# A change to a kernel

A Trainium2 kernel in raw Bass. Each change is traced through the code before it is run; then its result is given, and at the end why.

## The inputs

The reference program's inputs, by name, type and shape:

~~~text
x: float32 [16, 256, 256]
ctx_1024: float32 [16, 256, 256]
L0_attn_A_log: float32 [256, 16]
L0_attn_W_delta: float32 [256, 64]
L0_attn_W_dt: float32 [64, 256]
L0_attn_b_dt: float32 [256]
L0_attn_W_B: float32 [256, 16]
L0_attn_W_C: float32 [256, 16]
L0_attn_D: float32 [256]
L0_ffn_gate_kernel: float32 [256, 64]
L0_ffn_w0: float32 [64, 256, 512]
L0_ffn_w1: float32 [64, 256, 512]
L0_ffn_wo: float32 [64, 512, 256]
~~~

## The kernel

This version passes the check below. Parts that the changes do not touch are left out, as marked.

~~~python
from contextlib import ExitStack
import concourse.bass as bass
from concourse import mybir
ALU = mybir.AluOpType
ACT = mybir.ActivationFunctionType
AX_X = mybir.AxisListType.X
F32 = mybir.dt.float32
F16 = mybir.dt.float16
BF16 = mybir.dt.bfloat16
I32 = mybir.dt.int32
U32 = mybir.dt.uint32
P = 128
B, L, D = 16, 256, 256
N = 16
R = 64
E, F = 64, 512
DC = D // P
FC = F // P
TOK = B * L
TT = TOK // P
NP = B // 2
# ... lines 22 to 25 left out
DIRS = 2
# ... lines 27 to 32 left out
WALK = SEG * STEPS
assert WALK == (SEG - 1) * PITCH + ROWS
BLK = 4
# ... lines 36 to 38 left out
HALF = SEG * B
assert DIRS * SEG * B == P and DIRS * BLK * B == P
WRING = 4
RANKS = E - 1
WIDE = E // 2
ROOMS = ((0, 2, 1, 220, 20), (2, 14, 2, 190, 6), (16, 16, 2, 148, 2), (32, 32, 32, 128, 0))
ROOM = [top - step * (i // run) for _, n, run, top, step in ROOMS for i in range(n)]
def column(r):
    return 2 * r if r < WIDE else r + WIDE
LATE0 = column(RANKS)
# ... lines 49 to 55 stand in the diff
class Chip:
    pass
def run(K, *stages):
    for stage in stages:
        with ExitStack() as K.ctx:
            stage(K)
def settle(eng):
    eng.nop(nofuse=True)
# ... lines 64 to 112 left out
XR = 4
# ... lines 114 to 116 left out
def states(K):
    nc, sem = K.nc, K.sem
    BRING = CRING = 4
    URING, HRING, RING = 4, 3, 2
    WARM = 32
    with ExitStack() as c:
        sb = lambda name, shape, dt=F32: c.enter_context(nc.sbuf_tensor(name, shape, dt))
# ... lines 124 to 179 left out
        raw, set_up, da0, diag_ok = sem("st_raw"), sem("st_set_up"), sem("st_da0"), sem("st_diag_ok")
# ... lines 181 to 200 left out
        K.wave_in = sem("wave_in")
        constants = sem("st_constants")
        block = c.enter_context(nc.Block())
        slots = [(p, n) for p in range(-2, NP) for n in range(N)]
        LASTP = NP - 1
        real = lambda p: 0 <= p < NP
# ... lines 207 to 215 left out
        def dist_rows(b, z):
            at = (b * DIRS + z) * WALK
            return K.dist_dram[at:at + SEG * PITCH, :].rearrange("(s r) j -> r s j", r=PITCH)[0:ROWS, :, :]
        @block.sync
        def _(sp):
# ... lines 221 to 299 left out
        def _(pool):
# ... lines 301 to 305 left out
            nc.gpsimd.affine_select(out=mirror[:, :], in_=mirror[:, :], compare_op=ALU.not_equal, fill=1.0,
                                    base=1 - P, pattern=[[1, P]], channel_multiplier=1).then_inc(raw, 1)
            nc.gpsimd.affine_select(out=K.ident[:, :], in_=K.ident[:, :], compare_op=ALU.not_equal, fill=1.0, base=0,
                                    pattern=[[-1, P]], channel_multiplier=1).then_inc(raw, 1)
# ... lines 310 to 940 left out
def wave_constants(K, pool, done):
# ... lines 942 to 948 left out
    did(nc.gpsimd.affine_select(out=K.shift[:, :], in_=K.shift[:, :], compare_op=ALU.not_equal, fill=1.0, base=B,
                                pattern=[[-1, P]], channel_multiplier=1))
# ... lines 951 to 956 left out
def wave(K):
    nc, sem = K.nc, K.sem
    with ExitStack() as c:
        sb = lambda name, shape, dt=F32: c.enter_context(nc.sbuf_tensor(name, shape, dt))
        r = sb("wv_r", [P, STEPS + 1 + LAG, SW + 1])
        MR, CG = 8, 4
# ... lines 963 to 972 left out
        base = sb("wv_base", [P, 1])
# ... lines 974 to 984 left out
        met, turned, closing = sem("wv_met"), sem("wv_turned"), sem("wv_closing")
# ... lines 986 to 991 left out
        K.code_in = sem("code_in")
        block = c.enter_context(nc.Block())
        @block.gpsimd
        def _(pool):
# ... lines 996 to 1000 left out
            def from_row(t, row, fill):
                did(nc.gpsimd.affine_select(out=t, in_=t, compare_op=ALU.is_ge, fill=fill, base=-row, pattern=[[0, 1]],
                                            channel_multiplier=1))
# ... lines 1004 to 1019 left out
            imprecise = dict(allow_small_or_imprecise_dtypes=True)
            did(nc.gpsimd.memset(K.down[:, :], 0.0))
            did(nc.gpsimd.affine_select(out=K.down[:, :], in_=K.down[:, :], compare_op=ALU.not_equal, fill=1.0,
                                          base=-B, pattern=[[-1, P]], channel_multiplier=1))
# ... lines 1024 to 1033 left out
        def _(sp):
            for k in range(BLK):
                for s in range(SEG):
                    t0 = k * BR + s * LAG
                    sp.wait_ge(code_ok, 2 * ((t0 + BR + CG - 1) // CG))
                    for z in range(DIRS):
                        to, at = z * HALF + k * B, z * HALF + s * B
                        sp.dma_start(K.codes[to:to + B, s, :, :, :].rearrange("p i a j -> p (i a j)"),
                                     code[at:at + B, t0:t0 + BR, :, :].rearrange("p i a j -> p (i a j)")
                                     ).then_inc(K.code_in, 16)
            sp.wait_ge(K.code_in, 16 * BLK * SEG * DIRS)
        @block.vector
        def _(dve):
# ... lines 1047 to 1049 left out
            def code_left(g):
                t0, t1 = g * CG, min((g + 1) * CG, STEPS)
                at = t0 % MR
# ... lines 1053 to 1085 left out
            dve.wait_ge(turned, 1)
# ... lines 1087 to 1105 left out
        def _(act):
            def root(n):
                cols = slice(n * ROOTS * SW, min((n + 1) * ROOTS, STEPS) * SW)
                nc.scalar.activation(K.wave[:, cols], K.wave[:, cols], ACT.Sqrt).then_inc(roots, 1)
            root(0)
            root(1)
            for t in range(STEPS):
                if t % ROOTS == 0 and t + 2 * ROOTS < STEPS:
                    root(t // ROOTS + 2)
                act.wait_ge(e_mm, t + 1)
                nc.scalar.activation(r[:, t + LAG + 1, 0:1], e_ps[t % 4][:, 0:1], ACT.Identity,
                                     bias=K.edge_big[:, :]).then_inc(edge_ok, 1)
            act.wait_ge(met, SEG)
            nc.scalar.activation(minus[:, 1:1 + L], b_ps[:, 0:L], ACT.Copy, scale=-1.0).then_inc(turned, 1)
        @block.tensor
        def _(pe):
            for t in range(STEPS):
                pe.wait_ge(edge_ok, t + 1)
                pe.wait_ge(r_ok, t + 1)
                nc.tensor.matmul(e_ps[t % 4][:, 0:1], K.shift[:, :], r[:, t + 1, SW:SW + 1], start=True,
                                 stop=True).then_inc(e_mm, 1)
                s, late = divmod(t - (ROWS - 1), LAG)
                if s >= 0 and late == 0:
                    if s == 0:
                        pe.wait_ge(meeting, MEETING)
                    for z, into in ((0, f_ps), (1, b_ps)):
                        m = nc.tensor.matmul(into[:, s * SW:(s + 1) * SW], pick[:, z * SEG + s, :],
                                             r[:, t + 1, 1:SW + 1], start=True, stop=True)
                    m.then_inc(met, 1)
def trace_back(K):
    nc, sem = K.nc, K.sem
    with ExitStack() as c:
        sb = lambda name, shape, dt=F32: c.enter_context(nc.sbuf_tensor(name, shape, dt))
# ... lines 1139 to 1143 left out
        entry = sb("tb_entry", [P, 1])
        found = sb("tb_found", [P, 1])
        twice = sb("tb_twice", [P, 1])
        ex = sb("tb_ex", [P, BR])
        ex_i = sb("tb_ex_i", [P, BR], I32)
        hi_i = sb("tb_hi_i", [P, BR], I32)
# ... lines 1150 to 1156 stand in the diff
        up_ps = [c.enter_context(nc.psum_tensor(f"tb_up_ps{i}", [P, 512], F32)) for i in range(2)]
        ex_ps = [c.enter_context(nc.psum_tensor(f"tb_ex_ps{i}", [P, 512], F32)) for i in range(2)]
        rows = lambda g: K.codes[:, :, 2 * g:2 * g + 2, :, :].rearrange("p s i a j -> p i s a j")
# ... lines 1160 to 1163 left out
        set_up = sem("tb_set_up")
        cx_in = sem("tb_cx_in")
# ... lines 1166 to 1169 left out
        shifted = sem("tb_shifted")
        turned = sem("tb_turned")
        spread = sem("tb_spread")
# ... lines 1173 to 1208 stand in the diff
            def did(ins):
                n[0] += 1
                ins.then_inc(st, 1)
# ... lines 1212 to 1214 left out
            def shifted_twice(x):
                x = x[:, :]
                return bass.AP(x.tensor, x.offset + 1, [x.ap[0], (1, 2), (SW, SEG), (1, SW)])
# ... lines 1218 to 1231 left out
            for k in range(BLK - 1):
                dve.wait_ge(st, n[0])
                nc.vector.scalar_tensor_tensor(out=junk[0][:, :], in0=col[:, :], scalar=entry[:, :],
                                               in1=last[:, 2:2 + L], op0=ALU.is_equal, op1=ALU.mult,
                                               accum_out=found[:, :]).then_inc(gathered, 1)
# ... lines 1237 to 1241 left out
            for i in reversed(range(BR)):
# ... lines 1243 to 1246 left out
                did(nc.vector.tensor_tensor_reduce(out=junk[i % 2][:, :], in0=within[i % 2][:, :], in1=exits[:, i, :],
                                                   scale=1.0, scalar=0.0, op0=ALU.mult, op1=ALU.max,
                                                   accum_out=ex[:, i:i + 1]))
# ... lines 1250 to 1266 left out
            dve.wait_ge(turned, 1)
            for z in range(DIRS):
                for k in range(BLK):
                    q = k if z == 0 else BLK - 1 - k
                    at = slice((z * BLK + k) * B, (z * BLK + k + 1) * B)
# ... lines 1272 to 1274 left out
        def _(act):
            def take_up(g):
                act.wait_ge(up_mm, g + 1)
                nc.scalar.activation(ascent(g), up_ps[g % 2][:, :].rearrange("p (i s j) -> p i s j", i=2, j=SW),
                                     ACT.Relu, bias=K.less_one[:, :]).then_inc(up_ok, 1)
            def take_exits(g):
                act.wait_ge(ex_mm, g + 1)
                nc.scalar.activation(exits[:, 2 * g:2 * g + 2, :],
                                     ex_ps[g % 2][:, :].rearrange("p (i l) -> p i l", l=L),
                                     ACT.Relu).then_inc(exits_ok, 1)
            take_up(0)
            take_up(1)
            for g in range(PAIRS):
                take_exits(g)
                if g + 2 < PAIRS:
                    take_up(g + 2)
            act.wait_ge(turned, 2)
            for z in range(DIRS):
                for k in range(BLK):
                    q = k if z == 0 else BLK - 1 - k
                    at = slice((z * BLK + k) * B, (z * BLK + k + 1) * B)
                    m = nc.scalar.activation(K.lo[q * BR:(q + 1) * BR, z, :], lo_ps[0:BR, at], ACT.Copy)
            m.then_inc(spread, 1)
        @block.tensor
        def _(pe):
            def form_up(g):
                if g >= 2:
                    pe.wait_ge(up_ok, g - 1)
                nc.tensor.matmul(up_ps[g % 2][:, :], K.one16[:, :], leaving(g), start=True, stop=False)
                nc.tensor.matmul(up_ps[g % 2][:, :], K.one16[:, :], ascent(g), start=False, stop=True
                                 ).then_inc(up_mm, 1)
            def form_exits(g):
                pe.wait_ge(up_ok, g + 1)
                if g >= 2:
                    pe.wait_ge(exits_ok, g - 1)
                nc.tensor.matmul(ex_ps[g % 2][:, :], K.one16[:, :], K.below[:, :, :].rearrange("p i l -> p (i l)"),
                                 start=True, stop=False)
                nc.tensor.matmul(ex_ps[g % 2][:, :], K.one16[:, :], ascent(g), start=False, stop=False)
                nc.tensor.matmul(ex_ps[g % 2][:, :], K.exit16[:, :], leaving(g), start=False, stop=True
                                 ).then_inc(ex_mm, 1)
            form_up(0)
            form_up(1)
            for g in range(PAIRS):
                form_exits(g)
                if g + 2 < PAIRS:
                    form_up(g + 2)
            for k in range(BLK - 1):
                pe.wait_ge(gathered, k + 1)
                nc.tensor.matmul(s_ps[:, 0:1], shift[:, :], found[:, :], start=True, stop=True).then_inc(shifted, 1)
            for i in range(BR - 3):
                pe.wait_ge(st, LOOKING + 2 * i)
                for j in range(2):
                    nc.tensor.matmul(ex_ps[0][:, :], K.one16[:, :], K.below[:, :, :].rearrange("p i l -> p (i l)"),
                                     start=True, stop=True)
            pe.wait_ge(gathered, BLK)
            nc.tensor.transpose(hi_ps[0:BR, 0:P], hi[:, :], K.ident[:, :]).then_inc(turned, 1)
            nc.tensor.transpose(lo_ps[0:BR, 0:P], lo[:, :], K.ident[:, :]).then_inc(turned, 1)
def expand(K):
    nc, sem = K.nc, K.sem
    TABS, COUNTED, RANKED, ORDERED, TURNED, PLACED, LATE_FROM, LATE_OF = range(1, 9)
    ABOVE, LISTED, AT_RANK, ORDER, TABLE, MORE, SERVES = range(1, 8)
    with ExitStack() as c:
        sb = lambda name, shape, dt=F32: c.enter_context(nc.sbuf_tensor(name, shape, dt))
# ... lines 1338 to 1361 left out
        nth = sb("ex_nth", [P, TT, 2])
# ... lines 1363 to 1371 left out
        vacant = sb("ro_vacant", [P, L])
        listed = sb("ro_listed", [P, L])
        base = sb("ro_base", [P, 1])
        before = sb("ro_before", [P, E])
# ... lines 1376 to 1389 left out
        at = sb("ro_at", [E, LATE])
# ... lines 1391 to 1411 left out
        constant = sem("ex_constant")
# ... lines 1413 to 1417 left out
        hot_ok, sums_ok, rank_mm, picked_ok = (sem("ex_" + x) for x in ("hot_ok", "sums_ok", "rank_mm", "picked_ok"))
        xn_out = [sem(f"ex_xn_out{u}") for u in range(4)]
        st = sem("ex_steps")
# ... lines 1421 to 1427 stand in the diff
        def _(sp):
            for b in range(B):
                sp.wait_ge(xn_ok, b + 1)
                sp.dma_start(K.xn_dram[b * L:(b + 1) * L, :].rearrange("(t p) d -> p t d", p=P),
                             xn[b % 4][:, :, :]).then_inc(xn_out[b % 4], 16)
            sp.wait_ge(row_ok, ORDER)
            load_weights(K, sp, expert_at(K, sp, 0), 0)
            for u in range(4):
                sp.wait_ge(xn_out[u], 16 * (B // 4))
        @block.gpsimd
        def _(pool):
            imprecise = dict(allow_small_or_imprecise_dtypes=True)
# ... lines 1440 to 1448 left out
            def value(b):
                pool.wait_ge(hot_ok, b + 1)
                if b >= 3:
                    pool.wait_ge(list_mm, b - 2)
                hots, by_part = hot[b % 4][:, :, :, :], valued[b % 3]
                in_tile = K.in_tile[:, :].rearrange("p (t i e) -> p t i e", t=1, e=1).broadcast_to([P, 2, 2, E])
                tile_no = K.tile_no[:, 2 * b:2 * b + 2].rearrange("p (t i e) -> p t i e", i=1, e=1
                                                                  ).broadcast_to([P, 2, 2, E])
                nc.gpsimd.tensor_tensor(by_part[:, :, :, 0, :], hots, in_tile, ALU.mult)
                nc.gpsimd.tensor_tensor(by_part[:, :, :, 1, :], hots, tile_no, ALU.mult).then_inc(valued_ok, 1)
            def routing_constants():
                for r, n, run_, first, step in ROOMS:
                    nc.gpsimd.iota(room[:, r:r + n].rearrange("p (i a) -> p i a", a=run_),
                                   [[-step, n // run_], [0, run_]], base=first, channel_multiplier=0,
                                   **imprecise).then_inc(constant, 1)
                nc.gpsimd.memset(before[:, :], 1.0).then_inc(constant, 1)
                nc.gpsimd.memset(held[:, :], 0.0).then_inc(constant, 1)
                nc.gpsimd.memset(part[:, :], 1.0).then_inc(constant, 1)
                nc.gpsimd.iota(dump[:, :], [[1, L]], base=2 * TOK, channel_multiplier=L, **imprecise
                               ).then_inc(constant, 1)
                pool.wait_ge(constant, len(ROOMS) + 4)
                nc.gpsimd.affine_select(out=before[:, :], in_=before[:, :], compare_op=ALU.is_gt, fill=0.0,
                                        base=0, pattern=[[1, E]], channel_multiplier=-1).then_inc(constant, 1)
                nc.gpsimd.memset(one[:, :], 1.0).then_inc(constant, 1)
                nc.gpsimd.iota(number[:, :], [[1, 1]], base=0, channel_multiplier=1, **imprecise).then_inc(constant, 1)
                nc.gpsimd.iota(by_number[:, :], [[0, P]], base=0, channel_multiplier=1,
                               **imprecise).then_inc(constant, 1)
                lists = dict(compare_op=ALU.is_ge, base=E - 1, channel_multiplier=-1)
                nc.gpsimd.affine_select(out=part[:, :], in_=part[:, :], fill=2.0 * P, pattern=[[0, 1]],
                                        **lists).then_inc(constant, 1)
                nc.gpsimd.affine_select(out=dump[:, :], in_=dump[:, :], fill=0.0, pattern=[[0, L]],
                                        **lists).then_inc(constant, 1)
                nc.gpsimd.iota(base[:, :], [[1, 1]], base=0, channel_multiplier=CAP, **imprecise
                               ).then_inc(constant, 1)
                nc.gpsimd.iota(tie[:, :], [[-1, E]], base=E - 1, channel_multiplier=0, **imprecise
                               ).then_inc(constant, 1)
                nc.gpsimd.iota(my_tie[:, :], [[1, 1]], base=E - 1, channel_multiplier=-1,
                               **imprecise).then_inc(constant, 1)
                nc.gpsimd.iota(place[:, :], [[1, LATE]], base=0, channel_multiplier=0, **imprecise
                               ).then_inc(constant, 1)
# ... lines 1489 to 1503 stand in the diff
            for a, t, n in tiles_of(0):
                nc.gpsimd.indirect_dma_start(K.xg[0][0:n, a, :], None, K.xn_dram[:, :],
                                             bass.IndirectOffsetOnAxis(ap=K.table[0:n, t:t + 1], axis=0)
                                             ).then_inc(K.x_in[0], 16)
        @block.vector
        def _(dve):
# ... lines 1510 to 1584 left out
            def sum_up(b, t):
                dve.wait_ge(hot_ok, b + 1)
                if t:
                    dve.wait_ge(sums_ok, 2 * b + 1)
                elif b >= 1:
                    dve.wait_ge(sums_ok, 2 * b)
# ... lines 1591 to 1717 left out
        def _(act):
# ... lines 1719 to 1745 left out
            def added(b):
# ... lines 1747 to 1765 left out
        def _(pe):
# ... lines 1767 to 1794 left out
            def rank(b):
                pe.wait_ge(sums_ok, 2 * b + 1)
# ... lines 1797 to 1799 left out
                to = rank_ps[b % 2][:, 0:2, 0:E]
                nc.tensor.matmul(to, ones[:, :], prefix[:, ts, :], start=True, stop=False)
                nc.tensor.matmul(to, earlier[:, :], chosen[:, ts, :], start=False, stop=True).then_inc(rank_mm, 1)
# ... lines 1803 to 1827 left out
            pe.wait_ge(constant, ALL)
            nc.tensor.transpose(tab_ps[0:E, 0:P], room[:, :], K.ident[:, :]).then_inc(row_mm, 1)
            pe.wait_ge(sums_ok, TT)
            nc.tensor.matmul(my_count_ps, prefix[:, TT, :], ones[:, 0:1], start=True, stop=True)
            nc.tensor.matmul(count_row, ones[:, :], prefix[:, TT, :], start=True, stop=True).then_inc(row_mm, 1)
# ... lines 1833 to 1856 left out
def experts(K):
    nc, sem = K.nc, K.sem
    with ExitStack() as c:
        sb = lambda name, shape, dt=F32: c.enter_context(nc.sbuf_tensor(name, shape, dt))
        ps = lambda name, shape: c.enter_context(nc.psum_tensor(name, shape, F32))
        xg, x_in = K.xg, K.x_in
        o_sb = [sb(f"mo_o{u}", [P, 2, D]) for u in range(XR)]
        xt = [sb(f"mo_xt{u}", [P, DC, 2 * P]) for u in range(2)]
        silu = [sb(f"mo_silu{m}", [P, 2 * P]) for m in range(FC)]
        inter = [sb(f"mo_inter{m}", [P, 2 * P]) for m in range(FC)]
        ot = sb("mo_ot", [P, DC, 2 * P])
# ... lines 1868 to 1873 stand in the diff
        o_ps = [ps(f"mo_o_ps{u}", [P, 2, D]) for u in range(2)]
        o_out = [sem(f"mo_o_out{u}") for u in range(XR)]
# ... lines 1876 to 1882 stand in the diff
        tiles = tiles_of
        moved = lambda k: sum(16 * len(tiles(j)) for j in range(k % XR, k + 1, XR))
# ... lines 1885 to 1890 stand in the diff
        def _(sp):
            sp.wait_ge(x_in[0], moved(0))
            for k in range(1, WRING):
                load_weights(K, sp, expert_at(K, sp, k), k)
# ... lines 1895 to 1911 stand in the diff
                if k >= XR:
                    pool.wait_ge(turned, k - XR + 1)
                for a, at, n in tiles(k):
                    nc.gpsimd.indirect_dma_start(xg[k % XR][0:n, a, :], None, K.xn_dram[:, :],
                                                 bass.IndirectOffsetOnAxis(ap=K.table[0:n, at:at + 1], axis=0)
                                                 ).then_inc(x_in[k % XR], 16)
            def scatter(k):
                pool.wait_ge(o_ok, k + 1)
                for a, at, n in tiles(k):
# ... lines 1921 to 1936 stand in the diff
                    nc.gpsimd.tensor_copy(to[:, :], K.choice[:, LATE0:LATE0 + 1]).then_inc(indices, 1)
                    pool.wait_ge(turned, RANKS - XR + 1)
                    nc.gpsimd.indirect_dma_start(xg[LAST][:, 0, :], None, K.xn_dram[:, :],
                                                 bass.IndirectOffsetOnAxis(ap=K.table[:, LATE0:LATE0 + 1], axis=0)
                                                 ).then_inc(x_in[LAST], 16)
# ... lines 1942 to 1956 stand in the diff
                nc.gpsimd.tensor_copy(to[:, :], to_next[:, :]).then_inc(indices, 1)
            for u in range(XR):
                if u != LAST:
                    pool.wait_ge(o_out[u], moved_by(u))
            settle(pool)
        @block.tensor
        def _(pe):
            def turn(k, slot, x_at, n, two):
                pe.wait_ge(x_in[slot], x_at)
# ... lines 1966 to 1971 left out
                m.then_inc(turned, 1)
# ... lines 1973 to 1997 left out
            def back(k):
                pe.wait_ge(ot_ok, backs(k))
                if k >= 2:
                    pe.wait_ge(o_ok, k - 1)
# ... lines 2002 to 2007 left out
            for k in range(RANKS):
# ... lines 2009 to 2016 left out
                if not wide[k] and k >= 2:
                    pe.wait_ge(o_ok, k - 1)
# ... lines 2019 to 2025 left out
                if k == RANKS - WRING + 1:
                    pe.wait_ge(down_mm, k * FC)
                    pe.sem_inc(done, 1)
# ... lines 2029 to 2031 left out
            with pe.Fori(0, n) as g:
                k = g + RANKS
                turn(k, LAST, g * 16 + (moved_by(LAST) + 16), P, False)
                pe.wait_ge(K.w_in[r], g * 48 + (RANKS // WRING + 1) * 48)
                settle(pe)
                for m in range(FC):
                    up(k, r, RANKS % 2, m, P)
                pe.wait_ge(o_ok, k)
                for m in range(FC):
# ... lines 2041 to 2046 stand in the diff
                act.wait_ge(up_mm, k * FC + (m + 1))
                if not isinstance(k, int) or k >= 1:
                    act.wait_ge(inter_ok, k * FC + (m + 1 - FC))
                nc.scalar.activation(silu[m][:, 0:n], h_ps[m][:, 0, 0:n], ACT.Silu).then_inc(silu_ok, 1)
            nc.scalar.preload_act_table(ACT.Silu)
            for k in range(RANKS):
                for m in range(FC):
                    activate(k, m, room[k])
                if wide[k]:
                    act.wait_ge(down_mm, k * FC + FC)
                    if backs(k) > 1:
                        act.wait_ge(back_mm, backs(k) - 1)
                    nc.scalar.activation(ot[:, :, 0:room[k]], ot_ps[:, :, 0:room[k]], ACT.Copy).then_inc(ot_ok, 1)
            n = late_count(act)
# ... lines 2061 to 2066 stand in the diff
                dve.wait_ge(turned, k + 1)
                if not isinstance(k, int) or k >= 2:
                    dve.wait_ge(up_mm, k * FC + (FC - 2 * FC))
# ... lines 2070 to 2076 left out
            def take_out(k):
# ... lines 2078 to 2081 left out
                if k >= XR:
                    dve.wait_ge(o_out[k % XR], moved(k - XR))
                for a, _, n in tiles(k):
                    m = nc.vector.tensor_copy(o_sb[k % XR][0:n, a, :], o_ps[k % 2][0:n, a, :])
                m.then_inc(o_ok, 1)
            take_turned(0, 0, room[0])
            for k in range(RANKS):
# ... lines 2089 to 2092 left out
                if k + 1 < RANKS:
                    take_turned(k + 1, (k + 1) % 2, room[k + 1])
                if not wide[k]:
                    take_out(k)
            take_out(RANKS - 1)
# ... lines 2098 to 2136 stand in the diff
                    for g in range(G):
                        t = k * G + g
# ... lines 2139 to 2151 stand in the diff
    with ExitStack() as ctx:
        K.ctx = ctx
        sb = lambda name, shape, dt=F32: ctx.enter_context(nc.sbuf_tensor(name, shape, dt))
        K.sem = lambda name: ctx.enter_context(nc.semaphore(name))
        K.dist_dram = nc.dram_tensor("dist", (B * DIRS * WALK + SEG * PITCH - WALK, SW), F32, kind="Internal").ap()
# ... lines 2157 to 2163 stand in the diff
        K.w_b_dram, K.w_c_dram, K.d_skip_dram, K.gate_dram = w_b, w_c, d_skip, gate
        K.w0_dram, K.w1_dram, K.wo_dram = w0, w1, wo
        K.out_dram = out.rearrange("b l d -> (b l) d")
        K.x = sb("x", [P, TT, D])
        K.ident = sb("ident", [P, P])
        K.gate = sb("gate", [P, DC, E])
        K.hi = sb("hi", [P, 2, B])
        K.lo = sb("lo", [P, 2, B])
        K.entry0 = sb("entry0", [P, 1])
        K.down = sb("tb_down", [P, P])
        K.col16 = sb("tb_col", [P, L], F16)
        K.col_up = sb("tb_col_up", [P, L], F16)
        K.maps = [sb(f"tb_map{i}", [P, 2 + L], F16) for i in range(2)]
        K.below = sb("tb_below", [P, 2, L], F16)
        K.one16 = sb("tb_one16", [P, P], F16)
        K.exit16 = sb("tb_exit16", [P, P], F16)
        K.less_one = sb("tb_less_one", [P, 1])
        K.codes = sb("codes", [P, SEG, BR, 2, SW], F16)
        K.cx = K.codes[:, :, :, :, :].rearrange("p s i a j -> p (s i a j)").bitcast(F32).rearrange(
            "p (t d) -> p t d", d=D)
        with ExitStack() as c_wave:
            K.wave = c_wave.enter_context(nc.sbuf_tensor("wave", [P, STEPS * SW], F32))
            sb1 = lambda name, shape, dt=F32: c_wave.enter_context(nc.sbuf_tensor(name, shape, dt))
# ... lines 2187 to 2189 left out
            run(K, states)
            run(K, wave)
        K.col = sb("ex_col", [P, L])
        K.eps = sb("ex_eps", [P, 1])
        K.expert = sb("ex_expert", [P, E])
# ... lines 2195 to 2201 stand in the diff
        run(K, trace_back)
        sb3 = lambda name, shape, dt=F32: ctx.enter_context(nc.sbuf_tensor(name, shape, dt))
        K.w = [[sb3(f"w0_{r}", [P, DC, F]), sb3(f"w1_{r}", [P, DC, F]), sb3(f"wo_{r}", [P, FC, D])]
               for r in range(WRING)]
        K.w_in = [K.sem(f"w_in{r}") for r in range(WRING)]
        K.weight = sb3("weight", [P, 2, TT])
# ... lines 2208 to 2222 stand in the diff
def kernel(**inputs):
    import numpy as _np
# ... lines 2225 to 2238 left out
    got = tuple(r.results[0][f"out_{i}_dram"] for i in range(len(_OUTS)))
    return got[0]
~~~

## The check

Each version is built for the chip and then run in the instruction-level simulator with its race detector on. The run must end, and the outputs must be finite and agree with the reference within bounds. A version can fail by a data race, a semaphore race, a deadlock, NaN or inf, wrong values, a read of memory that it has not written, or a refusal by the build. The simulator fills memory that was never written with NaN and refuses most reads of bytes that still belong to an earlier tile.

## Change 1, to the kernel above

~~~diff
--- before.py
+++ after.py
@@ -49,7 +49,6 @@
 LATE = (2 * TOK + sum(max(0, P - 1 - w) for w in ROOM)) // P
 MT = LATE0 + 1
 CAP = TOK + 2 * P
-LINES = CAP * E // P
 DUMPS = P * 2 * P
 assert len(ROOM) == E and LATE + 2 <= 512 and CAP % (2 * P) == 0
 assert all(P < w <= 2 * P for w in ROOM[:WIDE]) and all(w <= P for w in ROOM[WIDE:]) and ROOM[RANKS] == P
@@ -1150,7 +1149,6 @@
         lo_i = sb("tb_lo_i", [P, BR], I32)
         hi = sb("tb_hi", [P, BR])
         lo = sb("tb_lo", [P, BR])
-        vacant = sb("tb_vacant", [P, LINES], I32)
         s_ps = c.enter_context(nc.psum_tensor("tb_s", [P, 512], F32))
         hi_ps = c.enter_context(nc.psum_tensor("tb_hi_ps", [P, 512], F32))
         lo_ps = c.enter_context(nc.psum_tensor("tb_lo_ps", [P, 512], F32))
@@ -1173,36 +1171,29 @@
         block = c.enter_context(nc.Block())
         @block.sync
         def _(sp):
-            sp.wait_ge(set_up, 2)
-            sp.dma_start(K.bucket_dram.rearrange("(p j) a -> p (j a)", p=P), vacant[:, :]).then_inc(cx_in, 16)
             sp.wait_ge(st, MAPPED)
             sp.wait_ge(exits_ok, PAIRS)
             for p in range(NP):
                 sp.dma_start(K.cx[:, p * PTT:(p + 1) * PTT, :],
                              K.ctx_dram[2 * p:2 * p + 2, :, :].rearrange("b (h p) d -> p (b h) d", p=P)
                              ).then_inc(cx_in, 16)
-            sp.wait_ge(cx_in, 16 * (NP + 1))
+            sp.wait_ge(cx_in, 16 * NP)
         @block.gpsimd
         def _(pool):
             imprecise = dict(allow_small_or_imprecise_dtypes=True)
-            nc.gpsimd.iota(vacant[:, 0:LINES // L * L], [[0, LINES // L], [1, L]], base=2 * TOK,
-                           channel_multiplier=L).then_inc(set_up, 1)
-            nc.gpsimd.iota(vacant[:, LINES // L * L:LINES], [[1, LINES % L]], base=2 * TOK,
-                           channel_multiplier=L).then_inc(set_up, 1)
             nc.gpsimd.memset(K.earlier[:, :], 1.0).then_inc(set_up, 1)
             nc.gpsimd.iota(K.col[:, :], [[1, L]], base=0, channel_multiplier=0, **imprecise).then_inc(set_up, 1)
             nc.gpsimd.memset(K.eps[:, :], EPS).then_inc(set_up, 1)
             nc.gpsimd.iota(K.expert[:, :], [[1, E]], base=0, channel_multiplier=0, **imprecise).then_inc(set_up, 1)
             nc.gpsimd.memset(K.prefix[:, 0:1, :], 0.0).then_inc(set_up, 1)
             nc.gpsimd.memset(K.ones[:, :], 1.0).then_inc(set_up, 1)
-            pool.wait_ge(set_up, 3)
+            pool.wait_ge(set_up, 1)
             nc.gpsimd.affine_select(out=K.earlier[:, :], in_=K.earlier[:, :], compare_op=ALU.is_gt, fill=0.0, base=0,
                                     pattern=[[1, P]], channel_multiplier=-1).then_inc(set_up, 1)
-            nc.gpsimd.iota(K.row[:, :, :], [[2 * P, TT], [1, 2]], base=0, channel_multiplier=2).then_inc(set_up, 1)
             nc.gpsimd.iota(K.place[:, :], [[1, L]], base=0, channel_multiplier=0, **imprecise).then_inc(set_up, 1)
             nc.gpsimd.iota(K.in_tile[:, :], [[1, 2]], base=0, channel_multiplier=2, **imprecise).then_inc(set_up, 1)
             nc.gpsimd.iota(K.tile_no[:, :], [[1, TT]], base=0, channel_multiplier=0, **imprecise).then_inc(set_up, 1)
-            pool.wait_ge(set_up, 13)
+            pool.wait_ge(set_up, 10)
         @block.vector
         def _(dve):
             n = [0]
@@ -1421,7 +1412,7 @@
         act_ok, row_mm, row_ok = (sem("ro_" + x) for x in ("act_ok", "row_mm", "row_ok"))
         block = c.enter_context(nc.Block())
         tile = lambda t: K.x[:, t, :]
-        ALL = 16 + len(ROOMS) + 1
+        ALL = 28 + len(ROOMS) + 1
         real = lambda b: 0 <= b < B
         beats = range(-2, B + 1)
         @block.sync
@@ -1489,15 +1480,37 @@
                 nc.gpsimd.iota(at[:, :], [[P, LATE]], base=0, channel_multiplier=0, **imprecise
                                ).then_inc(constant, 1)
                 nc.gpsimd.memset(K.late_of[:, :], 0).then_inc(constant, 1)
-                nc.gpsimd.memset(K.late_at[:, :], 0).then_inc(constant, 1)
+                nc.gpsimd.memset(K.late_at[:, :], 0.0).then_inc(constant, 1)
+                nc.gpsimd.iota(K.turn_no[:, :], [[1, LATE + 2]], base=0, channel_multiplier=0, **imprecise
+                               ).then_inc(constant, 1)
+                nc.gpsimd.memset(K.next_no[:, :], 1.0).then_inc(constant, 1)
+                nc.gpsimd.iota(K.twice_p[:, :], [[1, 1]], base=0, channel_multiplier=2, **imprecise
+                               ).then_inc(constant, 1)
+                nc.gpsimd.iota(K.dump_row[:, :], [[1, 1]], base=2 * TOK, channel_multiplier=1, **imprecise
+                               ).then_inc(constant, 1)
+                nc.gpsimd.iota(K.undump[:, :], [[1, 1]], base=-2 * TOK, channel_multiplier=-1, **imprecise
+                               ).then_inc(constant, 1)
+                nc.gpsimd.iota(K.window[:, :], [[1, P]], base=1, channel_multiplier=0, **imprecise
+                               ).then_inc(constant, 1)
+                nc.gpsimd.memset(K.entry[:, :, :], 1.0).then_inc(constant, 1)
+                nc.gpsimd.memset(K.digits[:, :], 0.0).then_inc(constant, 1)
+                pool.wait_ge(constant, ALL - 4)
+                nc.gpsimd.iota(K.entry[:, :, 1], [[1, TT]], base=0, channel_multiplier=0, **imprecise
+                               ).then_inc(constant, 1)
+                for part_, col_, n_ in ((0, 0, 1.0), (1, 0, 2.0 * P), (2, 1, 1.0)):
+                    nc.gpsimd.affine_select(out=K.digits[:, col_:col_ + 1], in_=K.digits[:, col_:col_ + 1],
+                                            compare_op=ALU.not_equal, fill=n_, base=-part_, pattern=[[0, 1]],
+                                            channel_multiplier=1).then_inc(constant, 1)
+                    pool.wait_ge(constant, ALL - 2 + part_)
             pool.wait_ge(reach_ok, 2)
             masks(0)
             masks(1)
             routing_constants()
-            for b in range(B):
+            for b in range(B + 2):
                 if real(b + 2):
                     masks(b + 2)
-                value(b)
+                if real(b - 2):
+                    value(b - 2)
             pool.wait_ge(row_ok, TABLE)
             for u in range(4):
                 pool.wait_ge(xn_out[u], 16 * (B // 4))
@@ -1868,6 +1881,16 @@
         index = sb("mo_index", [P, 1], I32)
         to = sb("mo_to", [P, 1], I32)
         to_next = sb("mo_to_next", [P, 1], I32)
+        start = sb("mo_start", [P, 1])
+        at_start = sb("mo_at_start", [P, LATE + 2])
+        rel = sb("mo_rel", [P, TT, 2])
+        past = sb("mo_past", [P, TT, 2])
+        inside = sb("mo_inside", [P, TT, 2])
+        ahead = sb("mo_ahead", [P, TT, 2])
+        nth = sb("mo_nth", [P, TT])
+        marks = sb("mo_marks", [P, TT, P], BF16)
+        sums = sb("mo_sums", [P, P])
+        named = sb("mo_named", [P, 1])
         h_ps = [ps(f"mo_h{m}", [P, 2, 2 * P]) for m in range(FC)]
         xt_ps = ps("mo_xt_ps", [P, DC, 2 * P])
         ot_ps = ps("mo_ot_ps", [P, DC, 2 * P])
@@ -1876,7 +1899,14 @@
         turned, xt_ok, up_mm, silu_ok, inter_ok, down_mm, ot_ok, back_mm, o_ok, indices = (
             sem("mo_" + x) for x in ("turned", "xt_ok", "up", "silu_ok", "inter_ok", "down", "ot_ok", "back", "o_ok",
                                      "indices"))
-        done, to_in = sem("mo_done"), sem("mo_to_in")
+        sums_ps, named_ps = ot_ps[0:3, 0, 0:P], ot_ps[:, 1, 0:2]
+        done = sem("mo_done")
+        seek, marked, sum_mm, sums_ok, named_mm = (
+            sem("mo_" + x) for x in ("seek", "marked", "sum_mm", "sums_ok", "named_mm"))
+        GOT, G = 4, 2
+        got = [sb(f"co_got{u}", [P, G, 2, D]) for u in range(GOT)]
+        got_in = [sem(f"co_got_in{u}") for u in range(GOT)]
+        added, out = sem("co_added"), sem("co_out")
         block = c.enter_context(nc.Block())
         room = [ROOM[r] for r in TURN]
         wide = [r < WIDE for r in TURN]
@@ -1885,6 +1915,7 @@
         moved_by = lambda u: sum(16 * len(tiles(j)) for j in range(u, RANKS, XR))
         backs = lambda k: sum(wide[:k + 1])
         LAST = RANKS % XR
+        SEEK = 10
         def late_count(eng):
             return eng.value_load(K.late_n[0:1, 0:1], min_val=1, max_val=LATE + 1)
         @block.sync
@@ -1895,17 +1926,24 @@
             for k in range(WRING, RANKS):
                 sp.wait_ge(down_mm, (k - WRING + 1) * FC)
                 load_weights(K, sp, expert_at(K, sp, k), k % WRING)
-            sp.wait_ge(K.placed, 2 * TT * 16)
             n = late_count(sp)
             with sp.Fori(0, n) as g:
-                at = sp.value_load(K.late_at[0:1, bass.ds(g + 1, 1)], min_val=0, max_val=E * CAP - P)
                 e = sp.value_load(K.late_of[0:1, bass.ds(g, 1)], min_val=0, max_val=E - 1)
-                sp.wait_ge(indices, g * 2 + 1)
-                settle(sp)
-                sp.dma_start(to_next[:, :], K.bucket_dram[bass.ds(at, P), :]).then_inc(to_in, 16)
                 sp.wait_ge(done, g + 1)
                 settle(sp)
                 load_weights(K, sp, e, RANKS % WRING)
+            for u in range(XR):
+                if u != LAST:
+                    sp.wait_ge(o_out[u], moved_by(u))
+            sp.wait_ge(o_out[LAST], n * 16 + moved_by(LAST))
+            settle(sp)
+            for k in range(TT // G):
+                if k >= GOT:
+                    sp.wait_ge(added, (k - GOT + 1) * 2 * G)
+                sp.dma_start(got[k % GOT][:, :, :, :],
+                             K.outs_dram[2 * k * G * P:2 * (k + 1) * G * P, :].rearrange("(t p i) d -> p t i d", p=P,
+                                                                                       i=2)
+                             ).then_inc(got_in[k % GOT], 16)
         @block.gpsimd
         def _(pool):
             def gather(k):
@@ -1921,16 +1959,9 @@
                     nc.gpsimd.indirect_dma_start(K.outs_dram[:, :],
                                                  bass.IndirectOffsetOnAxis(ap=K.choice[0:n, at:at + 1], axis=0),
                                                  o_sb[k % XR][0:n, a, :], None).then_inc(o_out[k % XR], 16)
-            def enter(n):
-                t, i = divmod(n, 2)
-                nc.gpsimd.indirect_dma_start(K.bucket_dram[:, :],
-                                             bass.IndirectOffsetOnAxis(ap=K.slot[:, t, i:i + 1], axis=0),
-                                             K.row[:, t, i:i + 1], None).then_inc(K.placed, 16)
             for k in range(1, XR):
                 gather(k)
             for k in range(RANKS):
-                for n in range(k, 2 * TT, RANKS):
-                    enter(n)
                 if k + XR < RANKS:
                     gather(k + XR)
                 if k + XR == RANKS:
@@ -1942,15 +1973,14 @@
                 scatter(k)
             n = late_count(pool)
             with pool.Fori(0, n) as g:
-                pool.wait_ge(turned, g + RANKS + 1)
+                pool.wait_ge(o_ok, g + RANKS + 1)
+                settle(pool)
+                nc.gpsimd.indirect_dma_start(K.outs_dram[:, :], bass.IndirectOffsetOnAxis(ap=to[:, :], axis=0),
+                                             o_sb[LAST][:, 0, :], None).then_inc(o_out[LAST], 16)
                 pool.wait_ge(indices, g * 2 + 2)
                 settle(pool)
                 nc.gpsimd.indirect_dma_start(xg[LAST][:, 0, :], None, K.xn_dram[:, :],
                                              bass.IndirectOffsetOnAxis(ap=index[:, :], axis=0)).then_inc(x_in[LAST], 16)
-                pool.wait_ge(o_ok, g + RANKS + 1)
-                settle(pool)
-                nc.gpsimd.indirect_dma_start(K.outs_dram[:, :], bass.IndirectOffsetOnAxis(ap=to[:, :], axis=0),
-                                             o_sb[LAST][:, 0, :], None).then_inc(o_out[LAST], 16)
                 pool.wait_ge(x_in[LAST], g * 16 + (moved_by(LAST) + 32))
                 pool.wait_ge(o_out[LAST], g * 16 + (moved_by(LAST) + 16))
                 settle(pool)
@@ -2041,6 +2071,14 @@
                     down(k, r, m, P)
                 pe.wait_ge(down_mm, k * FC + FC)
                 pe.sem_inc(done, 1)
+                pe.wait_ge(marked, g + 1)
+                settle(pe)
+                for t in range(TT):
+                    m = nc.tensor.matmul(sums_ps, K.entry[:, t, :], marks[:, t, :], start=(t == 0), stop=(t == TT - 1))
+                m.then_inc(sum_mm, 1)
+                pe.wait_ge(sums_ok, g + 1)
+                settle(pe)
+                nc.tensor.matmul(named_ps, sums[0:3, :], K.digits[0:3, :], start=True, stop=True).then_inc(named_mm, 1)
         @block.scalar
         def _(act):
             def activate(k, m, n):
@@ -2061,6 +2099,11 @@
             with act.Fori(0, n) as g:
                 for m in range(FC):
                     activate(g + RANKS, m, P)
+            for k in range(TT // G):
+                act.wait_ge(added, (k + 1) * 2 * G)
+                act.dma_start(K.out_dram[k * G * P:(k + 1) * G * P, :].rearrange("(t p) d -> p t d", p=P),
+                              K.x[:, k * G:(k + 1) * G, :]).then_inc(out, 16)
+            act.wait_ge(out, TT // G * 16)
         @block.vector
         def _(dve):
             def take_turned(k, u, n):
@@ -2098,39 +2141,59 @@
             n = late_count(dve)
             with dve.Fori(0, n) as g:
                 k = g + RANKS
-                dve.wait_ge(to_in, g * 16 + 16)
-                settle(dve)
-                nc.vector.tensor_scalar(index[:, :], to_next[:, :], 1, TOK - 1, ALU.arith_shift_right,
-                                        ALU.bitwise_and).then_inc(indices, 1)
                 take_turned(k, RANKS % 2, P)
                 for m in range(FC):
                     product(k, m, P)
                 dve.wait_ge(down_mm, k * FC + FC)
                 dve.wait_ge(o_out[LAST], g * 16 + moved_by(LAST))
                 nc.vector.tensor_copy(o_sb[LAST][:, 0, :], o_ps[RANKS % 2][:, 0, :]).then_inc(o_ok, 1)
-def combine(K):
-    nc, sem = K.nc, K.sem
-    RING, G = 4, 2
-    with ExitStack() as c:
-        got = [c.enter_context(nc.sbuf_tensor(f"co_got{u}", [P, G, 2, D], F32)) for u in range(RING)]
-        got_in = [sem(f"co_got_in{u}") for u in range(RING)]
-        added = sem("co_added")
-        out = sem("co_out")
-        block = c.enter_context(nc.Block())
-        @block.sync
-        def _(sp):
+                nc.vector.scalar_tensor_tensor(out=at_start[:, :], in0=K.turn_no[:, :], scalar=K.next_no[:, :],
+                                               in1=K.late_at[:, :], op0=ALU.is_equal, op1=ALU.mult,
+                                               accum_out=start[:, :]).then_inc(seek, 1)
+                dve.wait_ge(seek, g * SEEK + 1)
+                settle(dve)
+                nc.vector.tensor_scalar(K.next_no[:, :], K.next_no[:, :], 1.0, None, ALU.add).then_inc(seek, 1)
+                nc.vector.tensor_scalar(rel[:, :, :], K.slot[:, :, :], start[:, :], None, ALU.subtract).then_inc(seek, 1)
+                dve.wait_ge(seek, g * SEEK + 3)
+                settle(dve)
+                nc.vector.tensor_scalar(past[:, :, :], rel[:, :, :], 0.0, None, ALU.is_ge).then_inc(seek, 1)
+                dve.wait_ge(seek, g * SEEK + 4)
+                settle(dve)
+                nc.vector.scalar_tensor_tensor(out=inside[:, :, :], in0=rel[:, :, :], scalar=float(P), in1=past[:, :, :],
+                                               op0=ALU.is_lt, op1=ALU.mult).then_inc(seek, 1)
+                dve.wait_ge(seek, g * SEEK + 5)
+                settle(dve)
+                nc.vector.scalar_tensor_tensor(out=ahead[:, :, :], in0=rel[:, :, :], scalar=1.0, in1=inside[:, :, :],
+                                               op0=ALU.add, op1=ALU.mult).then_inc(seek, 1)
+                nc.vector.tensor_scalar(K.entry[:, :, 0], inside[:, :, 1], K.twice_p[:, :], None, ALU.add
+                                        ).then_inc(seek, 1)
+                dve.wait_ge(seek, g * SEEK + 7)
+                settle(dve)
+                nc.vector.tensor_tensor(nth[:, :], ahead[:, :, 0], ahead[:, :, 1], ALU.add).then_inc(seek, 1)
+                dve.wait_ge(seek, g * SEEK + 8)
+                settle(dve)
+                nc.vector.tensor_tensor(marks[:, :, :],
+                                        K.window[:, :].rearrange("p (t q) -> p t q", t=1).broadcast_to([P, TT, P]),
+                                        nth[:, :].rearrange("p (t q) -> p t q", q=1).broadcast_to([P, TT, P]),
+                                        ALU.is_equal).then_inc(marked, 1)
+                dve.wait_ge(sum_mm, g + 1)
+                settle(dve)
+                nc.vector.tensor_copy(sums[0:3, :], sums_ps).then_inc(sums_ok, 1)
+                dve.wait_ge(named_mm, g + 1)
+                dve.wait_ge(indices, g * 2 + 1)
+                settle(dve)
+                nc.vector.tensor_scalar(named[:, :], named_ps[:, 0:1], K.dump_row[:, :], None, ALU.add).then_inc(seek, 1)
+                dve.wait_ge(seek, g * SEEK + 9)
+                settle(dve)
+                nc.vector.scalar_tensor_tensor(out=to_next[:, :], in0=named_ps[:, 1:2], scalar=K.undump[:, :],
+                                               in1=named[:, :], op0=ALU.mult, op1=ALU.add).then_inc(seek, 1)
+                dve.wait_ge(seek, g * SEEK + 10)
+                settle(dve)
+                nc.vector.tensor_scalar(index[:, :], to_next[:, :], 1, TOK - 1, ALU.arith_shift_right,
+                                        ALU.bitwise_and).then_inc(indices, 1)
             for k in range(TT // G):
-                if k >= RING:
-                    sp.wait_ge(added, (k - RING + 1) * 2 * G)
-                sp.dma_start(got[k % RING][:, :, :, :],
-                             K.outs_dram[2 * k * G * P:2 * (k + 1) * G * P, :].rearrange("(t p i) d -> p t i d", p=P,
-                                                                                       i=2)
-                             ).then_inc(got_in[k % RING], 16)
-        @block.vector
-        def _(dve):
-            for k in range(TT // G):
-                u = k % RING
-                dve.wait_ge(got_in[u], k // RING * 16 + 16)
+                u = k % GOT
+                dve.wait_ge(got_in[u], k // GOT * 16 + 16)
                 for i in range(2):
                     if i:
                         dve.wait_ge(added, k * 2 * G + G)
@@ -2139,13 +2202,6 @@
                         nc.vector.scalar_tensor_tensor(out=K.x[:, t, :], in0=got[u][:, g, i, :],
                                                        scalar=K.weight[:, i, t:t + 1], in1=K.x[:, t, :],
                                                        op0=ALU.mult, op1=ALU.add).then_inc(added, 1)
-        @block.scalar
-        def _(act):
-            for k in range(TT // G):
-                act.wait_ge(added, (k + 1) * 2 * G)
-                act.dma_start(K.out_dram[k * G * P:(k + 1) * G * P, :].rearrange("(t p) d -> p t d", p=P),
-                              K.x[:, k * G:(k + 1) * G, :]).then_inc(out, 16)
-            act.wait_ge(out, TT // G * 16)
 def build(nc, x, ctx_in, a_log, w_delta, w_dt, b_dt, w_b, w_c, d_skip, gate, w0, w1, wo, out):
     K = Chip()
     K.nc = nc
@@ -2157,7 +2213,6 @@
         K.bc_dram = nc.dram_tensor("bc", (NP, 2 * N, PT), F32, kind="Internal").ap()
         K.xn_dram = nc.dram_tensor("xn", (TOK, D), F32, kind="Internal").ap()
         K.outs_dram = nc.dram_tensor("outs", (2 * TOK + DUMPS, D), F32, kind="Internal").ap()
-        K.bucket_dram = nc.dram_tensor("bucket", (E * CAP, 1), I32, kind="Internal").ap()
         K.x_dram = x.rearrange("b l d -> (b l) d")
         K.ctx_dram = ctx_in
         K.a_log_dram, K.w_delta_dram, K.w_dt_dram, K.b_dt_dram = a_log, w_delta, w_dt, b_dt
@@ -2195,7 +2250,6 @@
         K.prefix = sb("ex_prefix", [P, TT + 1, E], BF16)
         K.ones = sb("ex_ones", [P, P], BF16)
         K.earlier = sb("ex_earlier", [P, P], BF16)
-        K.row = sb("ex_row", [P, TT, 2], I32)
         K.place = sb("ex_place", [P, L], BF16)
         K.in_tile = sb("ex_in_tile", [P, 2], BF16)
         K.tile_no = sb("ex_tile_no", [P, TT], BF16)
@@ -2208,15 +2262,22 @@
         K.order = sb3("order", [P, E], I32)
         K.late_n = sb3("late_n", [P, 1], I32)
         K.late_of = sb3("late_of", [P, LATE + 2], I32)
-        K.late_at = sb3("late_at", [P, LATE + 2], I32)
+        K.late_at = sb3("late_at", [P, LATE + 2])
         K.choice = sb3("choice", [P, MT], I32)
         K.table = sb3("table", [P, MT], I32)
-        K.slot = sb3("slot", [P, TT, 2], I32)
-        K.placed = K.sem("placed")
+        K.slot = sb3("slot", [P, TT, 2])
+        K.turn_no = sb3("late_turn_no", [P, LATE + 2])
+        K.next_no = sb3("late_next_no", [P, 1])
+        K.twice_p = sb3("late_twice_p", [P, 1])
+        K.dump_row = sb3("late_dump_row", [P, 1])
+        K.undump = sb3("late_undump", [P, 1])
+        K.window = sb3("late_window", [P, P], BF16)
+        K.entry = sb3("late_entry", [P, TT, 3], BF16)
+        K.digits = sb3("late_digits", [P, 2])
         K.xg = [sb3(f"mo_xg{u}", [P, 2, D]) for u in range(XR)]
         K.x_in = [K.sem(f"mo_x_in{u}") for u in range(XR)]
         run(K, expand)
-        run(K, experts, combine)
+        run(K, experts)
 _INS = ['x', 'ctx_1024', 'L0_attn_A_log', 'L0_attn_W_delta', 'L0_attn_W_dt', 'L0_attn_b_dt', 'L0_attn_W_B',
         'L0_attn_W_C', 'L0_attn_D', 'L0_ffn_gate_kernel', 'L0_ffn_w0', 'L0_ffn_w1', 'L0_ffn_wo']
 _OUTS = [((B, L, D), 'float32')]
~~~

### Trace

**Step 1. Hunks in order.**
- Constants and trace_back: `LINES`, `vacant`, the bucket fill and the `K.row` iota go. The `set_up` waits become 1 and 10, and the `cx_in` wait becomes `16 * NP`.
- expand: `ALL` goes from `16 +` to `28 + len(ROOMS) + 1`. Twelve constant instructions are added, and `value` lags by two beats.
- experts, declarations: ten SBUF tensors, `got` (4 buffers), views `sums_ps` and `named_ps` inside `ot_ps`, and semaphores `seek`, `marked`, `sum_mm`, `sums_ok`, `named_mm`.
- experts, streams: SP loses the bucket fetch and gains the combine loads. Pool loses `enter` and scatters before gathering. PE gains a sum and a digit matmul. ACT gains the output DMAs. DVE gains the search and the combine.
- build: `K.slot` and `K.late_at` become fp32, seven late constants plus `next_no` appear, and `combine` disappears as a stage.

**Step 2. trace_back counts.** The old increments were two for vacant, six for memsets and iotas, then five: 13. Now it is six (earlier, col, eps, expert, prefix, ones) plus affine, place, in_tile and tile_no: 10. `pool.wait_ge(set_up, 1)` precedes the affine on `K.earlier`, whose memset is now the first increment of a FIFO queue. `cx_in` receives only NP loads, so `16 * NP` is exact. Printed lines hold no other `set_up` wait; some DVE lines are left out.

**Step 3. expand constants.** ROOMS gives 4. The old rest: before, held, part, dump (4); affine before, one, number, by_number (8); two affines (10); base, tie, my_tie, place (14); at, late_of, late_at (17). That is 21, the old `ALL`. The new ones are turn_no, next_no, twice_p, dump_row, undump, window, entry, digits: 8, total 29. `ALL` = 33, so `ALL - 4` = 29 is met. The entry iota makes 30 and the first affine 31 = `ALL - 2`; the next two give 32 and 33. Each in-place write of `digits` column 0 is therefore separated by a wait, and the PE wait on `ALL` is reachable.

**Step 4. Delayed `value`.** Does the lag starve anything? At b=0, masks(2); at b=2, masks(4) then value(0); at b=17, value(15). All 16 values are issued. `value(b)` waits `hot_ok` b+1 and, from b=3, `list_mm` b-2, so value(3) needs the list of batch 0, which follows value(0). A cycle would need masks(b+4) to wait on work that the other engines do only after value(b). The body of `masks` and the PE beat order are left out, so no cycle is shown. This remains an unseen risk.

**Step 5. Late search arithmetic.** On trip g, `next_no` is g+1, and `start` sums `(turn_no == next_no) * late_at`, hence `late_at[g+1]`, the element SP formerly loaded. It now needs `late_at` on every partition. The memset covers all partitions, but the DVE write is left out; the tensor is `[P, LATE + 2]`. That point cannot be decided from the print.

Slots reach at most 64 × 4352 = 278528, below 2^24, so fp32 is exact. `inside` selects 0 ≤ rel < 128, and `nth` is rel+1. A token's two choices sit in different experts' ranges, so only one is inside. `marks` compares with the window 1..128, exact in bf16. `entry` column 0 is 2p+i ≤ 255, exact in bf16; column 1 is t ≤ 31; column 2 is 1. Digits 1 and 256 yield 256t + 2p + i, the old `K.row`. A vacant position gives named + 0 = 2·TOK + q, and an occupied one subtracts exactly that back. For a vacancy, shift and mask yield q//2, a valid row.

**Step 6. Ordering on DVE.** The increments of `seek` per trip are start 1, next_no 2, rel 3, past 4, inside 5, ahead 6, entry 7, nth 8, named 9, to_next 10, which matches `SEEK = 10`. Each reader waits its producer, as the Trainium skill's VectorE page requires because the DRAIN does not make a same-engine read-after-write safe. Trip g+1 rewrites `start` after rel was waited at 3, `entry` and `marks` after `sum_mm` g+1, `sums` after `named_mm` g+1, and `named` after 10. Nothing is left unordered.

**Step 7. PSUM.** `h_ps` takes 4 banks, `xt_ps` 1, `ot_ps` 1, `o_ps` 2: eight, none added. `sums_ps` and `named_ps` share the bank of `ot_ps`, so collisions matter by bank and quadrant, as the Trainium skill's PSUM page says. PE sums, then DVE copies after `sum_mm`, then PE writes `named_ps` after `sums_ok`, and DVE reads after `named_mm`. The next sums wait `marked` g+2, which follows the seek-10 wait. ACT's last read of the bank precedes `ot_ok`, which PE's `back` awaits. The second start=True clears bits only after the first group is finished and copied.

**Step 8. indices, to, index.** Pool sets `indices` to 1 before the loop. In trip 0 DVE waits 1, writes `to_next`, then `index`, making 2. Pool has scattered with `to`, waits 2, gathers, waits `x_in` and `o_out`, copies `to`, making 3. In trip g the numbers are 2g+1, 2g+2, 2g+3, strictly alternating, so neither increment can stand in for the other. `index` is rewritten only after the gather completed. The gather into `xg[LAST]` lost `turned`, but `o_ok` g+RANKS+1 lies after `down_mm` of that turn, hence after its transposes.

**Step 9. Deadlock in the loop.** PE waits `marked` after raising `done`. DVE reaches `marked` through `down_mm` and `o_out[LAST]` of the previous trip, both earlier. Pool's scatter needs only `o_ok`. SP needs only `done`: 1 comes from k=60, and each trip adds one. Trip 0 needs 16 loads on `w_in[3]`: 15 static plus the first late one. No cycle closes.

**Step 10. Combine.** SP waits `o_out[u]` for three buffers and `n * 16 + moved_by(LAST)` for LAST, so all scatters have landed before `outs_dram` is read. Ring reuse waits `added` (k-3)·4, and ACT stores after `(k+1)·4`.

Could late scatters hit dump rows still being written by ranks 60 to 62? Buffer reuse in `take_out` and in the late loop orders ranks before these; for these three it needs one of them to be expert 0 with vacancies below place 128. That depends on data. The removed `vacant` fill gave late windows dump rows of the same kind.

**Step 11. Space and operands.** `got` is 16 KiB, `marks` 8 KiB, other additions about 3 KiB. Main residents are x 32, codes 32 (cx covers TT·D fp32), weights 48, xg 8, o_sb 8, xt/silu/inter/ot 14, giving about 170 KiB of roughly 208. Each DVE instruction has at most one PSUM tensor input; Pool touches SBUF and DRAM only. Both matmuls pair equal dtypes.

**Step 12. Forecast.** No printed line leads to a failure. What stays open is the unseen writer of `late_at` (wrong values if one partition only), the unseen `masks` waits (deadlock) and the dump rows. The riskiest new access is the shared `ot_ps` bank, closed by `pe.wait_ge(sums_ok, g + 1)` and `dve.wait_ge(named_mm, g + 1)`. The version is expected to pass.

Verdict before the run: it passes the check (chance of passing: 70 in 100).

### Result

The version failed with a data race.

~~~text
RaceCondition: Single-core race (core 0)
READ(mo_to) without proper synchronization with prior op WRITE(mo_to) which is Pool instruction #597, but this READ is only synchronized with Pool instructions through #414.
Prior Instruction I-12120 :  PL TensorCopy out=[dt.int32@mo_to_set:[[1, 128], [1, 1]]] in=[dt.int32@choice_set+95:[[96, 128], [1, 1]]]  update:S[mo_indices]++1
Current Instruction I-12167 :  PL DMACopy out=[dt.float32@outs_set:[[256, 40960], [1, 256]]] in=[dt.float32@mo_o3_set:[[512, 128], [1, 256]], dt.int32@mo_to_set:[[1, 128], [1, 1]], R[Pool_last_index_12165]] queue=qPoolDynamic mode=Copy oob_is_err=True cce_op=AluOpType.bypass single_packet=False ant_dge_precooked=False  update:S[mo_o_out3]+=16
~~~

## Trying a fix

The message sets a WRITE of `mo_to`, Pool TensorCopy #597 from `choice` column 95 (`LATE0` = 63 + 32), against a scatter that uses `to` as its offsets. The reader is synchronized only through Pool #414. The copy makes `indices` 1 before the late loop. The change moved the scatter ahead of `pool.wait_ge(indices, g * 2 + 2)`, so only `pool.wait_ge(o_ok, g + RANKS + 1)` precedes it. DVE raises that `o_ok` before it waits `indices` for `g * 2 + 1`, so no completion of the copy is carried. Queue order is no substitute. The copy closing trip g, which makes 2g+3, has the same gap to the next scatter. A Pool wait for `g * 2 + 1` covers both; waiting `g * 2 + 2` would needlessly put the scatter behind the search.

~~~diff
--- before.py
+++ after.py
@@ -1975,4 +1975,5 @@
             with pool.Fori(0, n) as g:
                 pool.wait_ge(o_ok, g + RANKS + 1)
+                pool.wait_ge(indices, g * 2 + 1)
                 settle(pool)
                 nc.gpsimd.indirect_dma_start(K.outs_dram[:, :], bass.IndirectOffsetOnAxis(ap=to[:, :], axis=0),
~~~

Before trip 0 the count 1 comes from the static copy; before trip g it is 2g+1, from the copy that closed the previous trip. Both stand earlier in Pool's stream, so no cycle forms. DVE adds 2g+2 only after its own wait for 2g+1, so it cannot stand in for the copy. No count or space changes. Faults in the later search, the shared bank or the left-out writer of `late_at` may still be hidden. Chance of passing: 80 in 100.

The patched version passed the check.

The run confirms that one wait on `indices` removes the race and that no later part of the changed loop fails the check; the patched version was not run on a chip. The patch cures the fault and adds no more order than needed: only the copy into `to` must be complete, the scatter still precedes the gather's wait, and no part of the change is given up.

## Why change 1 failed

An offset tensor is an operand that its indirect DMA reads, so the completion of its writer must be proved by a wait or an explicit drain on the path to that DMA, even when the same engine issued both.

Before the change, `pool.wait_ge(indices, g * 2 + 2)` stood before the scatter. It proved the copy complete because SP waited `g * 2 + 1` before it fetched `to_next` for DVE.

Whether a chip is exposed too is not shown. The Trainium skill's GPSIMD page says consecutive Pool instructions are no barrier between Q7 cores, and that a pair of cores builds the descriptors, while `to` spans 128 partitions. The long expert computation in between makes a stale read improbable, but orders nothing (not run).

The trace in hindsight. Step 8 failed. It wrote "Pool has scattered with `to`, waits 2" and checked the alternation of `indices` for `to_next` and `index`, then never asked what made `to` itself complete before the scatter.

Step 9 even stated "Pool's scatter needs only `o_ok`" and used it only against deadlock. Tracing `o_ok` back shows DVE's `tensor_copy` into `o_sb[LAST]`, which stands before `dve.wait_ge(indices, g * 2 + 1)`. The diff shows the wait on `g * 2 + 2` now below the scatter. Step 6 applied the missing question to VectorE, and Step 8 did not apply it to Pool.

Step 12 therefore named the wrong riskiest access, and its "No printed line leads to a failure" was false: the copy, the scatter and the waits between them are all printed. The other counts recomputed (33 for `ALL`, 10 for `SEEK`, 16 loads) hold. The dump-row doubt of Step 10 was never closed by argument; its lines are unchanged in the patched version, which passed the check.

To carry over. When a DMA is moved above a semaphore wait, list every operand, the offset tensor of an indirect DMA included, and find the wait or explicit drain that still proves each writer complete, the issuing engine's own instructions among them.
